# A change to a kernel

A Trainium2 kernel in Tile for eight cores. Each change is traced through the code before it is run; then its result is given, and at the end why.

## The inputs

From the reference program:

~~~python
kernel_name = 'mk_vit_tower_cls_d1_tok_img512_r4_086c2f'
~~~

The reference program's inputs, by name, type and shape, before any split over the cores:

~~~text
x: bfloat16 [64, 2, 104, 104]
cls_tok: bfloat16 [1, 1, 128]
L0_tok_gamma: bfloat16 [10, 104, 104]
L0_tok_beta: bfloat16 [10, 104, 104]
L0_tok_W: bfloat16 [128, 10, 8, 8]
L0_tok_b: bfloat16 [128]
L0_attn_Wq: bfloat16 [128, 128]
L0_attn_Wk: bfloat16 [128, 128]
L0_attn_Wv: bfloat16 [128, 128]
L0_attn_memory0: bfloat16 [128, 128]
L0_ffn_W: bfloat16 [7, 160, 160]
L0_ffn_b: bfloat16 [7, 160]
~~~

## The kernel

This version passes the check below.

~~~python
from concourse import mybir
import concourse.bass as bass
import concourse.tile as tile
import numpy as np
import ml_dtypes
from concourse.replica_groups import logical_to_physical_core_id, CoreAddress, get_dma_mask_from_physical
BF = mybir.dt.bfloat16
F32 = mybir.dt.float32
AL = mybir.AluOpType
AF = mybir.ActivationFunctionType
G = [list(range(8))]
AX = mybir.AxisListType.X
CH = [(0, 4), (4, 7), (7, 11), (11, 13)]
HALF = [(0, 7), (7, 13)]
PIECES = [(0, 4), (4, 7), (7, 13)]
GO = [0, 3, 4, 1, 2]
NPIX = 10.0 * 104 * 104
def input_shard_spec():
    return {}
def _consts():
    bf = ml_dtypes.bfloat16
    ca = np.zeros((128, 288), dtype=bf)
    for p in range(128):
        ca[p, p] = 1
    for s in range(2):
        for b in range(64):
            ca[64 * s + b, 128 + 2 * b + s] = 1
    for g in range(5):
        for c in range(2):
            for s in range(2):
                ca[g * 4 + c * 2 + s, 256 + c * 10 + g * 2 + s] = 1
    cb = np.zeros((128, 976), dtype=bf)
    for q in range(4):
        for k in range(2):
            for s in range(2):
                cb[q * 4 + k * 2 + s, (2 * q + s) * 64:(2 * q + s) * 64 + 64] = 1
    for p in range(128):
        cb[p, 512 + p % 64] = 1
        cb[p, 512 + 64 + p % 64] = 1
    cen = np.eye(128) - 1.0 / 128
    cb[:, 640:768] = cen.astype(bf)
    for b in range(64):
        cb[b, 768 + b] = 1
    cb[:, 832] = 1.0 / 128
    for q in range(4):
        for s in range(2):
            cb[:, 836 + q * 4 + s] = -1
            cb[:, 852 + q * 4 + 2 + s] = 1
    for q in range(16):
        for sx in range(2):
            cb[0, 896 + q * 4 + 2 + sx] = 1
    for c in range(2):
        for i in range(8):
            for j in range(8):
                px = c * 64 + i * 8 + j
                h = 0 if i < 4 else 1
                cb[px, 960 + h] = 1
                if j < 4:
                    cb[px, 960 + 4 + 2 + h] = 1
                else:
                    cb[px, 960 + 8 + 2 + h] = 1
    ct = np.zeros((8, 128, 144), dtype=bf)
    gm = np.ones((8, 128, 5, 13, 2), dtype=bf)
    for r in range(8):
        sr = min(2 * r, 11)
        for s in range(2):
            row = sr + s
            ok = (r <= 5) or (r == 6 and s == 1)
            for half in range(2):
                w = 1.0 if (row == 0 and half == 0) or (row == 12 and half == 1) else 2.0
                ct[r, 64 * s:64 * s + 64, half] = (1 + 2 * w) if ok else 0
                ct[r, 64 * s:64 * s + 64, 2 + half] = -w if ok else 0
            ct[r, 64 * s:64 * s + 64, 4] = 0.0 if ok else 1e30
            for c in range(2):
                for i in range(8):
                    for j in range(8):
                        px = c * 64 + i * 8 + j
                        for g in range(1, 5):
                            down = g >= 3
                            right = g in (2, 4)
                            if down and row == 0 and i < 4:
                                gm[r, px, g, :, s] = 0
                            if (not down) and row == 12 and i >= 4:
                                gm[r, px, g, :, s] = 0
                            if (not right) and j < 4:
                                gm[r, px, g, 0, s] = 0
                            if right and j >= 4:
                                gm[r, px, g, 12, s] = 0
    ct[:, :, 6:136] = gm.reshape(8, 128, 130)
    for r in range(8):
        ct[r, :, 136:136 + r] = 1
    return ca, cb, ct
def kernel(tc, ins, outs):
    nc = tc.nc
    out = outs[0]
    V, S, P, T = nc.vector, nc.scalar, nc.gpsimd, nc.tensor
    ET = mybir.EngineType
    ca_np, cb_np, ct_np = _consts()
    cad = nc.inline_tensor(ca_np, name="cad")
    cbd = nc.inline_tensor(cb_np, name="cbd")
    ctd = nc.inline_tensor(ct_np, name="ctd")
    with tc.sbuf_pool(name="sbuf", bufs=1) as pool, tc.psum_pool(name="pa", bufs=3) as ppa, tc.psum_pool(name="pb", bufs=3) as ppb, tc.psum_pool(name="pm", bufs=2) as pm:
        def sb(shape, dt, name):
            return pool.tile(shape, dt, name=name)
        def A(shape, dt, name):
            return ppa.tile(shape, dt, name=name, tag="a")
        def B(shape, dt, name):
            return ppb.tile(shape, dt, name=name, tag="b")
        def M(shape, dt, name):
            return pm.tile(shape, dt, name=name, tag="m")
        x = ins["x"][:, :, :, :].rearrange("b c i j -> b c (i j)")
        gb_in = [ins[n][:, :, :].rearrange("g i j -> g (i j)") for n in ("L0_tok_gamma", "L0_tok_beta")]
        xs = [sb([128, 8 + 1664 + 8], BF, f"xs{c}") for c in range(2)]
        xm = [t[:, 8:8 + 1664] for t in xs]
        wz = sb([128, 512], BF, "wz")
        gmr = [sb([20, 832], BF, f"gmr{k}") for k in range(2)]
        ca = sb([128, 288], BF, "ca")
        cb = sb([128, 976], BF, "cb")
        ct = sb([128, 144], BF, "ct")
        mi = sb([128, 7, 128], BF, "mi")
        W = sb([128, 640], BF, "W")
        W3 = sb([128, 4, 128], BF, "W3")
        brow = sb([1, 128], BF, "brow")
        ccol = sb([128, 1], BF, "ccol")
        crow = sb([64, 128], BF, "crow")
        wsq = sb([1, 2], F32, "wsq")
        sta = sb([128, 8, 2], F32, "sta")
        Sall = sb([128, 8, 128], BF, "Sall")
        oa = sb([128, 8, 13, 128], BF, "oa")
        o = sb([128, 13, 128], BF, "o")
        GX = {ET.PE, ET.Activation, ET.DVE, ET.Pool, ET.SP}
        def img(c, off, n):
            v = x[:, c, 0:n]
            return bass.AP(v.tensor, v.offset + off, [list(v.ap[0]), [1, n]])
        ncol = len(PIECES)
        with tc.collective(replica_groups=G, shared_outs=[sta[:], Sall[:], oa[:]], sems=2 + 2 * ncol) as cc, tc.manual_schedule(engines=GX):
            sems = cc.sems
            V.memset(xs[0][0:64, 0:424], 0.0)
            V.memset(xs[0][64:128, 0:8], 0.0)
            V.memset(xs[1][64:128, 1256:1680], 0.0)
            V.memset(xs[1][0:64, 1672:1680], 0.0)
            V.memset(xs[1][:, 0:8], 0.0)
            V.memset(xs[0][:, 1672:1680], 0.0)
            V.memset(wz[:], 0.0)
            for arm in tc.SwitchCoreId([ET.SP, ET.Activation], n=128):
                r = arm.logical % 8
                r0 = min(2 * r, 11) * 832
                D = nc.sync.dma_start
                D(out=xm[0][64:128], in_=img(0, r0 + 416, 1664))
                S.dma_start(out=gmr[0][:], in_=gb_in[0][:, r0:r0 + 1664].rearrange("g (s f) -> g s f", s=2))
                if r == 0:
                    D(out=xm[0][0:64, 416:1664], in_=img(0, r0, 1248))
                else:
                    D(out=xm[0][0:64], in_=img(0, r0 - 416, 1664))
                D(out=xm[1][0:64], in_=img(1, r0 - 416, 1664))
                n1 = 1248 if r >= 6 else 1664
                D(out=xm[1][64:128, 0:n1], in_=img(1, r0 + 416, n1))
                D(out=ct[:], in_=ctd[r])
                D(out=W[:], in_=ins["L0_tok_W"][:, :, :, :].rearrange("e c i j -> e (c i j)"))
                D(out=gmr[1][:], in_=gb_in[1][:, r0:r0 + 1664].rearrange("g (s f) -> g s f", s=2))
            P.dma_start(out=ca[:], in_=cad[:])
            nc.sync.dma_start(out=cb[:], in_=cbd[:])
            for i, n in enumerate(["L0_attn_Wq", "L0_attn_Wk", "L0_attn_Wv", "L0_attn_memory0"]):
                nc.sync.dma_start(out=W3[:, (0, 1, 3, 2)[i]], in_=ins[n][:, :])
            P.dma_start(out=crow[:], in_=ins["cls_tok"][0, :, :].broadcast_to([64, 128]))
            gt = sb([128, 5, 16, 2, 2], BF, "gt")
            V.memset(wsq[:], 1.0)
            eps7 = sb([128, 1], F32, "eps7")
            V.memset(eps7[:], 1e-7)
            V.memset(gt[:], 0.0)
            dum = M([128, 512], F32, "dum")
            def warm(n):
                for k in range(n):
                    T.matmul(dum[:], wz[:, 0:128], wz[:], start=True, stop=True)
            warm(7)
            S.activation(wsq[:, 1:2], wsq[:, 0:1], AF.Sqrt)
            ident = ca[:, 0:128]
            perm = ca[:, 128:256]
            selc = [ca[0:20, 256:266], ca[0:20, 266:276]]
            mk = cb[0:16, 0:512].rearrange("p (q b) -> p q b", b=64)
            cen = cb[:, 640:768]
            d64 = cb[:, 768:832]
            o128 = cb[:, 832:833]
            selk = [cb[:, 836:852], cb[:, 852:868]]
            krow = cb[0:1, 896:960]
            wcol = cb[:, 960:972].rearrange("p (k f) -> p k f", k=3)
            pf = sb([128, 8], F32, "pf")
            cf = sb([128, 128], F32, "cf")
            xp = sb([128, 13, 128], BF, "xp")
            xq = [sb([128, 14, 128], BF, f"xq{a}") for a in range(2)]
            def relay(eng, dst, w0, w1, row0, col0, c):
                n = w1 - w0
                base = 8 + row0 * 104 + col0 + 8 * w0
                src = xs[c][:, base:base + 7 * 104 + 8 * n]
                src = bass.AP(src.tensor, src.offset, [list(src.ap[0]), [8, n], [104, 8], [1, 8]])
                d = dst[:, w0:w1, 64 * c:64 * c + 64].rearrange("p w (i j) -> p w i j", i=8)
                (S.copy if eng is S else eng.tensor_copy)(d, src)
            gmx = [sb([20, 13, 64], BF, f"gmx{k}") for k in range(2)]
            def grelay(eng, k):
                eng.tensor_copy(gmx[k][:].rearrange("p w (i j) -> p w i j", j=8), gmr[k][:].rearrange("p (i w j) -> p w i j", i=8, w=13))
            gps = []
            def gtrans(k, gf=None):
                if gf is None:
                    gf = M([128, 160], F32, f"gps{k}")
                g = gf[:, 0:130].rearrange("p (j k) -> p j k", k=10)
                for j in range(13):
                    for c in range(2):
                        T.matmul(g[64 * c:64 * c + 64, j], gmx[k][:, j], selc[c], start=True, stop=True)
                gps.append((g, gf))
            gtm = sb([128, 5, 13, 2], BF, "gtm")
            def gview(k):
                return gps[k][0].rearrange("p j (g s) -> p g j s", s=2)
            st = sb([128, 2, 6], F32, "st")
            sqx = sb([128, 2, 128], BF, "sqx")
            (a0, b0), (a1, b1) = HALF
            grelay(P, 0)
            gtrans(0)
            warm(4)
            cls = sb([128, 64], BF, "cls")
            cst = sb([64, 8], F32, "cst")
            cj = sb([64, 128], F32, "cj")
            accs = sb([128, 2, 4], F32, "accs")
            junk = sb([128, 416], BF, "junk")
            junkv = sb([128, 416], BF, "junkv")
            def accum(k, h):
                S.activation(junk[:], xs[1][:, 424 + 416 * h:840 + 416 * h], (AF.Copy, AF.Square)[k], accum_out=accs[:, k, 2 + h:3 + h])
            for c in range(2):
                relay(V, xp, a0, b0, 4, 0, c)
                relay(V, xq[0], a0, b0 + 1, 0, -4, c)
                relay(V, xq[1], a0, b0 + 1, 8, -4, c)
                if c == 0:
                    relay(V, xp, a1, b1, 4, 0, c)
                    relay(P, xq[0], a1 + 1, b1 + 1, 0, -4, c)
                    relay(P, xq[1], a1 + 1, b1 + 1, 8, -4, c)
                    P.dma_start(out=brow[:], in_=ins["L0_tok_b"][:].unsqueeze(0))
                else:
                    relay(P, xp, a1, b1, 4, 0, c)
                    relay(P, xq[0], a1 + 1, b1 + 1, 0, -4, c)
                    relay(P, xq[1], a1 + 1, b1 + 1, 8, -4, c)
                if c == 1:
                    accum(1, 0)
                    accum(1, 1)
                    S.activation(sqx[:, 0:2], xp[:, 0:13:12], AF.Square)
                for h in range(2):
                    v = xs[c][:, 424 + 416 * h:840 + 416 * h]
                    i = 2 * c + h
                    if c == 0:
                        V.tensor_scalar(junkv[:], v, 1.0, 0.0, AL.mult, AL.add, accum_out=accs[:, 0, i:i + 1])
                    if c == 0:
                        S.activation(junk[:], v, AF.Square, accum_out=accs[:, 1, i:i + 1])
                if c == 0:
                    S.copy(gt[:, :, 0:13, 0, :], gview(0))
            V.tensor_tensor(gtm[:], gview(0), ct[:, 6:136].rearrange("p (g j s) -> p g j s", g=5, s=2), AL.mult)
            V.tensor_copy(pf[:], ct[:, 0:8])
            grelay(P, 1)
            P.dma_start(out=ccol[:], in_=ins["cls_tok"][0, :, :].rearrange("o e -> e o"), allow_slow_non_contiguous=True)
            gx = sb([128, 5, 13, 64, 2], BF, "gx")
            def trans(h, al, which, d):
                a, b = HALF[h]
                n = b - a
                if which == 0:
                    d[0] = al([128, n, 64, 2], BF, f"pe{h}")
                    for k in range(n):
                        T.matmul(d[0][:, k], xp[:, a + k], perm, is_transpose=True)
                else:
                    q = which - 1
                    d[which] = al([128, n + 1, 64, 2], BF, f"p{q}{h}")
                    for k in range(n + 1):
                        T.matmul(d[which][:, k], xq[q][:, a + k], perm, is_transpose=True)
            def srcs(h, d):
                n = HALF[h][1] - HALF[h][0]
                return [d[0][:, 0:n], d[2][:, 0:n], d[2][:, 1:n + 1], d[1][:, 0:n], d[1][:, 1:n + 1]]
            def gam(h, srcs, g):
                a, b = HALF[h]
                V.tensor_tensor(gx[:, g, a:b], srcs[g], gtm[:, g, a:b].unsqueeze(2).broadcast_to([128, b - a, 64, 2]), AL.mult)
            SS = sb([128, 2, 2, 128], BF, "SS")
            cv = [None] * 4
            def conv(c, al, gs):
                a, b = CH[c]
                if cv[c] is None:
                    cv[c] = al([128, b - a, 128], F32, f"cv{c}")
                for g in gs:
                    T.matmul(cv[c][:].rearrange("p j t -> p (j t)"), WT[:, g], gx[:, g, a:b].rearrange("p j b s -> p j s b"), start=(g == GO[0]), stop=False)
            d0, d1 = {}, {}
            WT = sb([128, 5, 128], BF, "WT")
            WX = sb([128, 2, 128], BF, "WX")
            MP = sb([128, 2, 128], BF, "MP")
            P0cT = MP[:, 1]
            MM = sb([128, 2, 128], BF, "MM")
            McT, Mc = MM[:, 0], MM[:, 1]
            WvT = sb([128, 128], BF, "WvT")
            Y = sb([128, 2, 128], BF, "Y")
            Y2 = sb([128, 128], BF, "Y2")
            GT = sb([128, 64], BF, "GT")
            GB = sb([16, 4, 128], BF, "GB")
            vcl = sb([1, 128], BF, "vcl")
            ucl = sb([128, 64], BF, "ucl")
            scl = sb([128, 128], BF, "scl")
            ocl = sb([64, 128], BF, "ocl")
            h2c = sb([64, 128], F32, "h2c")
            ch = sb([64, 4], F32, "ch")
            cjk = sb([64, 128], F32, "cjk")
            tot = sb([128, 2], F32, "tot")
            ms = sb([128, 10], F32, "ms")
            dg = sb([128, 2, 64], BF, "dg")
            srow = sb([16, 64], BF, "srow")
            St = sb([16, 8, 64], BF, "St")
            trans(0, A, 0, d0)
            wps = M([128, 5, 128], BF, "wps")
            for g in range(5):
                T.matmul(wps[:, g], W[:, 128 * g:128 * g + 128], ident, is_transpose=True)
            trans(0, A, 1, d0)
            trans(0, A, 2, d0)
            s0 = srcs(0, d0)
            S.copy(WT[:], wps[:])
            accum(0, 0)
            trans(1, B, 0, d1)
            tx = M([128, 2, 2, 128], F32, "tx")
            for q in range(2):
                T.matmul(tx[:, 0, q], xp[:, 12 * q], ident, start=True, stop=True)
            for q in range(2):
                T.matmul(tx[:, 1, q], sqx[:, q], ident, start=True, stop=True)
            S.copy(SS[:], tx[:])
            accum(0, 1)
            trans(1, B, 1, d1)
            for g in GO:
                gam(0, s0, g)
            conv(0, A, GO[0:3])
            gtile = M([128, 160], F32, "gps1")
            sf = gtile[:, 130:138].rearrange("p (k f) -> p k f", k=2)
            for k in range(2):
                for q in range(2):
                    T.matmul(sf[:, k], SS[:, k, q], wcol[:, q + 1], start=(q == 0), stop=(q == 1))
            tps = M([128, 2, 128], BF, "tps")
            T.matmul(tps[:, 0], W3[:, 2], ident, is_transpose=True)
            T.matmul(tps[:, 1], W3[:, 3], ident, is_transpose=True)
            S.copy(WX[:], tps[:])
            S.activation(cj[:], crow[:], AF.Copy, scale=1.0 / 128, accum_out=cst[:, 2:3])
            S.activation(cj[:], crow[:], AF.Square, accum_out=cst[:, 1:2])
            V.tensor_tensor(st[:, :, 4:6], sf[:, :, 2:4], pf[:, 2:4].unsqueeze(1).broadcast_to([128, 2, 2]), AL.mult)
            V.tensor_tensor(st[:, :, 0:4].rearrange("p k (c h) -> p k c h", c=2), accs[:].rearrange("p k (c h) -> p k c h", c=2), pf[:, 0:2].unsqueeze(1).unsqueeze(1).broadcast_to([128, 2, 2, 2]), AL.mult)
            sp = sb([128, 2], F32, "sp")
            V.tensor_reduce(sp[:], st[:], AX, AL.add)
            P.tensor_scalar(cf[:], cb[:, 512:640], 1.0 / NPIX, None, AL.mult)
            cc.remote_dma_broadcast_einops(sta[:], sp[:], remote_sem=sems[0], repeat="R p f -> S p R f")
            trans(1, B, 2, d1)
            gtrans(1, gtile)
            s1 = srcs(1, d1)
            S.copy(gt[:, :, 0:13, 1, :], gview(1))
            conv(1, A, GO[0:3])
            P.tensor_tensor(cst[:, 4:5], cst[:, 2:3], cst[:, 2:3], AL.mult)
            P.tensor_scalar(cst[:, 3:4], cst[:, 1:2], 1.0 / 128, 1e-5, AL.mult, AL.add)
            P.tensor_tensor(cst[:, 5:6], cst[:, 3:4], cst[:, 4:5], AL.subtract)
            for g in GO[0:3]:
                gam(1, s1, g)
            P.tensor_copy(cls[:], ccol[:].broadcast_to([128, 64]))
            GTp = M([128, 64], F32, "GTp")
            for g in range(5):
                T.matmul(GTp[:], WT[:, g], gt[:, g].rearrange("p j k s -> p (j k s)"), start=(g == 0), stop=False)
            T.matmul(GTp[:], brow[:], krow, start=False, stop=True)
            S.copy(GT[:], GTp[:])
            cc.wait_inc(sems[0], 16, acquire=[sta[:]])
            V.tensor_reduce(tot[:], sta[:].rearrange("p r k -> p k r"), AX, AL.add)
            gam(1, s1, GO[3])
            gam(1, s1, GO[4])
            sps = M([128, 512], F32, "sps")
            def fill(k):
                for _ in range(k):
                    T.matmul(sps[:, 320:512], wz[:, 0:128], wz[:, 0:192], start=True, stop=True)
            T.matmul(sps[:, 0:2], cf[:], tot[:], start=True, stop=True)
            S.copy(ms[:, 0:1], sps[:, 0:1])
            S.activation(ms[:, 8:9], sps[:, 0:1], AF.Square)
            S.activation(ms[:, 2:3], sps[:, 1:2], AF.Identity, bias=eps7[:])
            S.activation(ms[:, 1:2], ms[:, 8:9], AF.Sqrt, bias=ms[:, 2:3], scale=-1.0)
            P.tensor_scalar(dg[:, 0], d64, ms[:, 0:1], None, AL.mult)
            V.tensor_scalar(dg[:, 1], d64, ms[:, 1:2], None, AL.mult)
            conv(0, A, GO[3:5])
            GBp = M([16, 4, 128], BF, "GBp")
            for c, (a, b) in enumerate(CH):
                T.matmul(GBp[:, c], GT[:, 4 * a:4 * a + 16], ident, is_transpose=True)
            conv(1, A, GO[3:4])
            V.tensor_tensor(ms[:, 3:4], ms[:, 1:2], ms[:, 1:2], AL.mult)
            V.scalar_tensor_tensor(ms[:, 5:6], ms[:, 3:4], 1e-5, pf[:, 4:5], AL.mult, AL.add)
            for k in range(2):
                T.matmul(sps[0:16, 64:128], selk[k], dg[:, k], start=(k == 0), stop=(k == 1))
            S.copy(srow[:], sps[0:16, 64:128])
            conv(1, A, GO[4:5])
            S.copy(GB[:], GBp[:])
            conv(2, A, GO[0:3])
            V.tensor_tensor(St[:], mk, srow[:].unsqueeze(1).broadcast_to([16, 8, 64]), AL.mult)
            V.reciprocal(ms[:, 7:8], ms[:, 3:4])
            V.reciprocal(cst[:, 5:6], cst[:, 5:6])
            P.tensor_scalar(cst[:, 6:7], cst[:, 5:6], 64.0, None, AL.mult)
            epc = ms[:, 5:6]
            hX = sb([128, 13, 128], BF, "hX")
            Ux = sb([128, 13, 128], BF, "Ux")
            sq = sb([128, 13, 128], BF, "sq")
            ht = sb([128, 13, 128], BF, "ht")
            hz = sb([128, 13, 128], BF, "hz")
            vv = sb([128, 13, 128], BF, "vv")
            t1 = sb([128, 13], F32, "t1")
            t2 = sb([128, 13], F32, "t2")
            e2 = sb([128, 13], F32, "e2")
            vs = sb([128, 13], F32, "vs")
            rsd = sb([128, 13], F32, "rsd")
            zd = sb([128, 13], F32, "zd")
            St_b = sb([128, 128], BF, "St_b")
            T0b = sb([128, 128], BF, "T0b")
            def corr(c):
                n = CH[c][1] - CH[c][0]
                T.matmul(cv[c][:].rearrange("p j t -> p (j t)"), GB[:, c], St[:, 0:2 * n], start=False, stop=True)
            corr(0)
            corr(1)
            mps = M([128, 2, 128], F32, "mps")
            T.matmul(mps[:, 0], W3[:, 0], W3[:, 1], start=True, stop=True)
            T.matmul(mps[:, 1], W3[:, 0], WX[:, 0], start=True, stop=True)
            conv(2, A, GO[3:5])
            corr(2)
            stb = B([128, 512], F32, "stb")
            stp = stb[:, 0:26].rearrange("p (k j) -> p k j", k=2)
            vp = [None] * 4
            tp = [None] * 2
            def tok(c):
                a, b = CH[c]
                for j in range(a, b):
                    T.matmul(tp[c // 2][:, j - CH[c // 2 * 2][0]], hX[:, j], ident, is_transpose=True)
                for j in range(a, b):
                    T.matmul(vp[c][:, j - a], hX[:, j], WvT[:], start=True, stop=True)
            def stats(c):
                a, b = CH[c]
                for j in range(a, b):
                    T.matmul(sps[:, 448 + j:449 + j], hX[:, j], o128, start=True, stop=True)
                for j in range(a, b):
                    T.matmul(stp[:, 1, j:j + 1], sq[:, j], o128, start=True, stop=True)
            def chain(a, b):
                S.activation(t1[:, a:b], stp[:, 0, a:b], AF.Square)
                V.scalar_tensor_tensor(t2[:, a:b], stp[:, 1, a:b], epc, t1[:, a:b], AL.add, AL.subtract)
                V.reciprocal(vs[:, a:b], t2[:, a:b])
            def vsc(c):
                a, b = CH[c]
                V.tensor_tensor(vv[:, a:b], vp[c][:], vs[:, a:b].unsqueeze(2).broadcast_to([128, b - a, 128]), AL.mult)
            def hte(eng, c):
                a, b = CH[c]
                q0 = CH[c // 2 * 2][0]
                (S.copy if eng is S else V.tensor_copy)(ht[:, a:b], tp[c // 2][:, a - q0:b - q0])
            def tacc(c):
                a, b = CH[c]
                for j in range(a, b):
                    T.matmul(Tp[:, 0:128], ht[:, j], vv[:, j], start=(j == 0), stop=(j == 12))
            def uproj(c, al):
                a, b = CH[c]
                up = al([128, b - a, 128], F32, f"up{c}")
                T.matmul(up[:].rearrange("p j t -> p (j t)"), McT, hX[:, a:b].rearrange("p j t -> p (j t)"), start=True, stop=True)
                return up
            def hxe(eng, c):
                a, b = CH[c]
                (S.copy if eng is S else V.tensor_copy)(hX[:, a:b], cv[c][:])
            def sqe(eng, c):
                a, b = CH[c]
                if eng is S:
                    S.activation(sq[:, a:b], cv[c][:], AF.Square)
                else:
                    eng.tensor_tensor(sq[:, a:b], hX[:, a:b], hX[:, a:b], AL.mult)
            pos = [None] * 4
            offm = {}
            scal = [A, A, A]
            def scores(grps, eng):
                ncols = sum((CH[c][1] - CH[c][0] - jj) * 64 for c, jj in grps)
                nm = f"{grps[0][0]}_{grps[0][1]}"
                scp = A([128, ncols], F32, f"scp{nm}")
                scs = sb([128, ncols], BF, f"scs{nm}")
                off = 0
                for c, jj in grps:
                    a, b = CH[c]
                    n = b - a
                    w = (n - jj) * 64
                    for s in range(2):
                        T.matmul(scp[64 * s:64 * s + 64, off:off + w], hX[:, a + jj, 64 * s:64 * s + 64], Ux[:, a + jj:b, 64 * s:64 * s + 64], start=True, stop=True)
                    for q in range(jj, n):
                        offm[(c, jj, q)] = (scs, off + 64 * (q - jj))
                    off += w
                (S.copy if eng is S else V.tensor_copy)(scs[:], scp[:])
            def fbase(c):
                a, b = CH[c]
                for j in range(b - a):
                    for s in range(2):
                        rhs = D[:, c - 1, s] if c else T0b[:]
                        if c or s:
                            T.matmul(pos[c][64 * s:64 * s + 64, j], Ux[:, a + j, 64 * s:64 * s + 64], rhs, start=False, stop=False)
            def apply_(c):
                a, b = CH[c]
                for j in range(b - a):
                    for jj in range(j + 1):
                        scs, off = offm[(c, jj, j)]
                        for s in range(2):
                            T.matmul(pos[c][64 * s:64 * s + 64, j], scs[64 * s:64 * s + 64, off:off + 64], vv[64 * s:64 * s + 64, a + jj], start=False, stop=False)
            def resid(c, al):
                a, b = CH[c]
                pos[c] = al([128, b - a, 128], F32, f"po{c}")
                T.matmul(pos[c][:].rearrange("p j t -> p (j t)"), ident, hz[:, a:b].rearrange("p j t -> p (j t)"), start=True, stop=False)
            Pb = sb([128, 128], BF, "Pb")
            bn = sb([128, 13, 6], F32, "bn")
            f = sb([128, 8, 13], F32, "f")
            sm = sb([128, 13, 2], F32, "sm")
            def pfin(c):
                a, b = CH[c]
                for j in range(b - a):
                    T.matmul(pos[c][:, j], hX[:, a + j], Pb[:], start=False, stop=(j == b - a - 1))
            def bstat(c):
                a, b = CH[c]
                return [lambda j=j: V.bn_stats(bn[:, j], pos[c][:, j - a]) for j in range(a, b)]
            def small(a, b):
                q = slice(a, b)
                return [
                    lambda: V.tensor_tensor(f[:, 1, q], bn[:, q, 1], bn[:, q, 4], AL.subtract),
                    lambda: V.tensor_tensor(sm[:, q], bn[:, q, 1:3], bn[:, q, 4:6], AL.add),
                    lambda: V.scalar_tensor_tensor(f[:, 1, q], f[:, 1, q], 32.0, f[:, 1, q], AL.mult, AL.mult),
                    lambda: V.tensor_tensor(f[:, 3, q], sm[:, q, 1], e2[:, q], AL.add),
                    lambda: V.tensor_tensor(f[:, 3, q], f[:, 3, q], f[:, 1, q], AL.add),
                    lambda: V.reciprocal(f[:, 3, q], f[:, 3, q]),
                    lambda: S.activation(f[:, 4, q], f[:, 3, q], AF.Sqrt, scale=128.0)]
            def small2(a, b):
                q = slice(a, b)
                return [
                    lambda: V.scalar_tensor_tensor(f[:, 5, q], sm[:, q, 0], -0.5, f[:, 4, q], AL.mult, AL.mult),
                    lambda: V.tensor_tensor(f[:, 4, q], f[:, 4, q], rsd[:, q], AL.add)]
            def fin(c, engs):
                a, b = CH[c]
                for j in range(len(engs)):
                    if engs[j] is None:
                        continue
                    A_, B_ = f[:, 4, a + j:a + j + 1], f[:, 5, a + j:a + j + 1]
                    if engs[j] is S:
                        S.activation(o[:, a + j], pos[c][:, j], AF.Identity, bias=B_, scale=A_)
                    else:
                        V.tensor_scalar(o[:, a + j], pos[c][:, j], A_, B_, AL.mult, AL.add)
            def run(*ls):
                ls = [list(l) for l in ls]
                while any(ls):
                    for l in ls:
                        if l:
                            l.pop(0)()
            def chain0(a, b):
                V.tensor_copy(t1[:, a:b], stp[:, 0, a:b])
                V.scalar_tensor_tensor(t1[:, a:b], t1[:, a:b], -1.0, t1[:, a:b], AL.mult, AL.mult)
            def chain(a, b):
                V.scalar_tensor_tensor(t2[:, a:b], stp[:, 1, a:b], epc, t1[:, a:b], AL.add, AL.add)
                V.reciprocal(vs[:, a:b], t2[:, a:b])
            def means(c):
                for j in range(*CH[c]):
                    T.matmul(sps[:, 448 + j:449 + j], hX[:, j], o128, start=True, stop=True)
            def sqs(c):
                for j in range(*CH[c]):
                    T.matmul(stp[:, 1, j:j + 1], sq[:, j], o128, start=True, stop=True)
            def hzv(a, b):
                V.tensor_tensor(hz[:, a:b], ht[:, a:b], zd[:, a:b].unsqueeze(2).broadcast_to([128, b - a, 128]), AL.mult)
            hxe(S, 0)
            S.copy(Y[:], mps[:])
            hxe(S, 1)
            hxe(S, 2)
            sqe(V, 0)
            sqe(V, 1)
            sqe(V, 2)
            conv(3, B, GO)
            corr(3)
            mp2 = M([128, 3, 128], F32, "mp2")
            T.matmul(mp2[:, 0], Y[:, 0], cen, start=True, stop=True)
            T.matmul(mp2[:, 1], cen, Y[:, 1], start=True, stop=True)
            T.matmul(mp2[:, 2], cen, WX[:, 1], start=True, stop=True)
            for c in range(3):
                means(c)
            hxe(S, 3)
            S.activation(WvT[:], mp2[:, 2], AF.Copy, scale=0.01)
            S.copy(Y2[:], mp2[:, 0])
            for c in range(3):
                sqs(c)
            tp[0] = A([128, 7, 128], BF, "tpA")
            vp[0] = A([128, 4, 128], F32, "vp0")
            vp[1] = A([128, 3, 128], F32, "vp1")
            sqe(V, 3)
            for j in range(0, 7):
                T.matmul(tp[0][:, j], hX[:, j], ident, is_transpose=True)
            means(3)
            sqs(3)
            S.activation(t1[:], sps[:, 448:461], AF.Square)
            S.copy(P0cT, mp2[:, 1])
            V.scalar_tensor_tensor(t2[:], stp[:, 1], epc, t1[:], AL.add, AL.subtract)
            V.reciprocal(vs[:], t2[:])
            for j in range(0, 4):
                T.matmul(vp[0][:, j], hX[:, j], WvT[:], start=True, stop=True)
            vsc(0)
            mp3 = M([128, 2, 128], F32, "mp3")
            T.matmul(mp3[:, 0], Y2[:], cen, start=True, stop=True)
            T.matmul(mp3[:, 1], cen, Y2[:], start=True, stop=True)
            T.matmul(sps[0:1, 128:256], ccol[:], WvT[:], start=True, stop=True)
            S.copy(ht[:, 0:7], tp[0][:])
            S.copy(MM[:], mp3[:])
            P.tensor_tensor(mi[:], Mc.unsqueeze(1).broadcast_to([128, 7, 128]), ct[:, 136:143].unsqueeze(2).broadcast_to([128, 7, 128]), AL.mult)
            S.activation(vcl[:], sps[0:1, 128:256], AF.Copy, scale=cst[0:1, 6:7])
            for j in range(4, 7):
                T.matmul(vp[1][:, j - 4], hX[:, j], WvT[:], start=True, stop=True)
            vsc(1)
            tp[1] = B([128, 6, 128], BF, "tpB")
            vp[2] = B([128, 4, 128], F32, "vp2")
            vp[3] = stb[:, 256:512].rearrange("p (j e) -> p j e", j=2)
            for j in range(7, 13):
                T.matmul(tp[1][:, j - 7], hX[:, j], ident, is_transpose=True)
            T.matmul(sps[:, 256:320], McT, cls[:], start=True, stop=True)
            T.matmul(sps[:, 320:448], crow[0:1], vcl[:], start=True, stop=True)
            for j in range(7, 11):
                T.matmul(vp[2][:, j - 7], hX[:, j], WvT[:], start=True, stop=True)
            for j in range(11, 13):
                T.matmul(vp[3][:, j - 11], hX[:, j], WvT[:], start=True, stop=True)
            S.copy(ht[:, 7:13], tp[1][:])
            V.tensor_copy(scl[:], sps[:, 320:448])
            V.tensor_copy(ucl[:], sps[:, 256:320])
            vsc(2)
            for j in (11, 12):
                S.activation(vv[:, j], vp[3][:, j - 11], AF.Copy, scale=vs[:, j:j + 1])
            Tp = M([128, 512], F32, "Tp")
            def tfill(k):
                for _ in range(k):
                    T.matmul(Tp[:, 128:512], wz[:, 0:128], wz[:, 0:384], start=False, stop=False)
            D = sb([128, 4, 2, 128], BF, "D")
            def facc(s, c):
                for j in range(*CH[c]):
                    T.matmul(Fp[s][:, c], ht[64 * s:64 * s + 64, j], vv[64 * s:64 * s + 64, j], start=(j == CH[c][0]), stop=(j == CH[c][1] - 1), skip_group_check=True)
            tacc(0)
            up0 = uproj(0, A)
            V.tensor_copy(Ux[:, 0:4], up0[:])
            S.activation(zd[:], t2[:], AF.Sqrt, scale=ms[:, 7:8])
            for j in range(7, 13):
                P.tensor_scalar(hz[:, j], ht[:, j], zd[:, j:j + 1], None, AL.mult)
            tacc(1)
            Fp = [M([128, 4, 128], F32, "Fp0")]
            facc(0, 0)
            facc(0, 1)
            tacc(2)
            tacc(3)
            S.copy(St_b[:], Tp[:, 0:128])
            cc.remote_dma_broadcast_einops(Sall[:], St_b[:], remote_sem=sems[1], repeat="R p f -> S p R f")
            scores([(0, 0), (0, 1)], S)
            facc(0, 2)
            facc(0, 3)
            S.copy(D[:, :, 0], Fp[0][:])
            hzv(0, 4)
            scores([(0, 2), (0, 3)], V)
            V.tensor_tensor(D[:, 1, 0], D[:, 0, 0], D[:, 1, 0], AL.add)
            V.tensor_tensor(D[:, 2, 0], D[:, 1, 0], D[:, 2, 0], AL.add)
            V.tensor_tensor(T0b[:], D[:, 2, 0], D[:, 3, 0], AL.add)
            S.activation(cst[:, 7:8], cst[:, 5:6], AF.Sqrt)
            resid(0, B)
            up1 = uproj(1, A)
            S.copy(Ux[:, 4:7], up1[:])
            apply_(0)
            fbase(0)
            scores([(1, 0), (1, 1), (1, 2)], S)
            V.tensor_scalar(e2[:], t2[:], 1.28e-3, None, AL.mult)
            hzv(4, 7)
            pxp = M([128, 128], F32, "pxp")
            T.matmul(pxp[:], Mc, scl[:], start=True, stop=False)
            T.matmul(pxp[:], ident, P0cT, start=False, stop=False)
            cc.wait_inc(sems[1], 16, acquire=[Sall[:]])
            for k in range(7):
                T.matmul(pxp[:], mi[:, k], Sall[:, k], start=False, stop=(k == 6))
            S.copy(Pb[:], pxp[:])
            pfin(0)
            run(bstat(0))
            Fp.append(A([128, 3, 128], F32, "Fp1"))
            for c in range(3):
                facc(1, c)
            up2 = uproj(2, A)
            S.copy(D[:, 0:3, 1], Fp[1][:])
            S.copy(Ux[:, 7:11], up2[:])
            P.tensor_tensor(D[:, 0, 1], D[:, 0, 1], T0b[:], AL.add)
            P.tensor_tensor(D[:, 1, 1], D[:, 0, 1], D[:, 1, 1], AL.add)
            P.tensor_tensor(D[:, 2, 1], D[:, 1, 1], D[:, 2, 1], AL.add)
            S.activation(rsd[:], vs[:], AF.Sqrt)
            resid(1, B)
            apply_(1)
            run(small(0, 4))
            run(small2(0, 4))
            fin(0, [S, S, S, S])
            up3 = uproj(3, A)
            V.tensor_copy(Ux[:, 11:13], up3[:])
            fbase(1)
            pfin(1)
            scores([(2, 0), (2, 1)], V)
            run(bstat(1))
            scores([(2, 2), (2, 3), (3, 0), (3, 1)], V)
            cp2 = M([64, 128], F32, "cp2")
            T.matmul(cp2[:], cls[:], P0cT, start=True, stop=False)
            T.matmul(cp2[:], ucl[:], scl[:], start=False, stop=True)
            V.scalar_tensor_tensor(h2c[:], cp2[:], cst[:, 7:8], crow[:], AL.mult, AL.add)
            resid(2, B)
            fbase(2)
            apply_(2)
            pfin(2)
            run(small(4, 7))
            run(bstat(2))
            run(small2(4, 7))
            fin(1, [S, S, S])
            resid(3, A)
            fbase(3)
            apply_(3)
            pfin(3)
            run(bstat(3))
            run(small(7, 13))
            cb6 = sb([64, 6], F32, "cb6")
            V.bn_stats(cb6[:], h2c[:])
            V.bn_aggr(ch[:, 0:2], cb6[:])
            run(small2(7, 13))
            fin(2, [S, S, S, S])
            P.tensor_scalar(ch[:, 1:2], ch[:, 1:2], 1e-5, None, AL.add)
            V.reciprocal(ch[:, 1:2], ch[:, 1:2])
            fin(3, [V, V])
            S.activation(ch[:, 2:3], ch[:, 1:2], AF.Sqrt)
            outv = out[:, :, :]
            V.tensor_scalar(ch[:, 3:4], ch[:, 0:1], ch[:, 2:3], None, AL.mult)
            V.tensor_scalar(ch[:, 2:3], ch[:, 2:3], 1.0, None, AL.add)
            V.tensor_scalar(ocl[:], h2c[:], ch[:, 2:3], ch[:, 3:4], AL.mult, AL.subtract)
            for arm in tc.SwitchCoreId([ET.Pool, ET.SP], n=128):
                me = arm.logical % 8
                base = arm.logical - me
                tgt = logical_to_physical_core_id(base, 0)
                if me == 0:
                    cc.wait_entry_barrier(synchronizes=[oa[:]])
                    def store(eng, src, r0, r1, a, b):
                        if r0 == 6:
                            eng.dma_start(out=outv[:, 157 + a:157 + b, :], in_=src[64:128, a:b])
                            return
                        ov = outv[:, 0:1, :]
                        dims = [[13 * 128, 2], [170 * 128, 64]]
                        if r1 > r0 + 1:
                            dims.append([26 * 128, r1 - r0])
                        dst = bass.AP(ov.tensor, ov.offset + (1 + 26 * r0 + a) * 128, dims + [[1, (b - a) * 128]])
                        eng.dma_start(out=dst, in_=src)
                    def own(k):
                        a, b = PIECES[k]
                        store(nc.sync, o[:, a:b].rearrange("p t e -> p (t e)"), 0, 1, a, b)
                    own(0)
                    own(1)
                    for k, (a, b) in enumerate(PIECES):
                        for far in range(2):
                            rs = [1, 2, 3] if not far else [4, 5, 6]
                            tot_inc = 0
                            for r in rs:
                                m = get_dma_mask_from_physical(logical_to_physical_core_id(base + r, 0), tgt)
                                tot_inc += bin(m).count("1")
                            cc.wait_inc(sems[2 + 2 * k + far], tot_inc, acquire=[oa[:, rs[0]:rs[-1] + 1, a:b]])
                            for r in rs:
                                store(P if r in (3, 5, 6) else nc.sync, oa[:, r] if r == 6 else oa[:, r, a:b].rearrange("p t e -> p (t e)"), r, r + 1, a, b)
                        if k == 0:
                            own(2)
                    nc.sync.dma_start(out=outv[:, 0, :], in_=ocl[:])
                elif me <= 6:
                    far = 1 if me >= 4 else 0
                    myp = logical_to_physical_core_id(arm.logical, 0)
                    pa = CoreAddress.from_physical(tgt)
                    mask = get_dma_mask_from_physical(myp, tgt)
                    for k, (a, b) in enumerate(PIECES):
                        cc.remote_dma(oa[:, me, a:b], o[:, a:b], remote_sem=sems[2 + 2 * k + far], pid=pa.pnc, routing_id=pa.rid, dma_engine_mask=mask)
~~~

## The check

Each version is built for the chip and then run in the instruction-level simulator with its race detector on. The run must end, and the outputs must be finite and agree with the reference within bounds. A version can fail by a data race, a semaphore race, a deadlock, NaN or inf, wrong values, a read of memory that it has not written, or a refusal by the build. The simulator fills memory that was never written with NaN and refuses most reads of bytes that still belong to an earlier tile. Tile gives a tile its slot at its first write; tiles of one tag take their slots in the order in which the code first writes them, while other ready work may be reordered; a deadlock over slots is found when the kernel is built.

## Change 1, to the kernel above

~~~diff
--- before.py
+++ after.py
@@ -567,60 +567,53 @@
             T.matmul(mp2[:, 0], Y[:, 0], cen, start=True, stop=True)
             T.matmul(mp2[:, 1], cen, Y[:, 1], start=True, stop=True)
             T.matmul(mp2[:, 2], cen, WX[:, 1], start=True, stop=True)
-            for c in range(3):
+            for c in range(4):
                 means(c)
             hxe(S, 3)
             S.activation(WvT[:], mp2[:, 2], AF.Copy, scale=0.01)
             S.copy(Y2[:], mp2[:, 0])
-            for c in range(3):
+            S.activation(t1[:], sps[:, 448:461], AF.Square)
+            sqe(V, 3)
+            for c in range(4):
                 sqs(c)
+            V.scalar_tensor_tensor(t2[:], stp[:, 1], epc, t1[:], AL.add, AL.subtract)
+            V.reciprocal(vs[:], t2[:])
             tp[0] = A([128, 7, 128], BF, "tpA")
             vp[0] = A([128, 4, 128], F32, "vp0")
             vp[1] = A([128, 3, 128], F32, "vp1")
-            sqe(V, 3)
-            for j in range(0, 7):
-                T.matmul(tp[0][:, j], hX[:, j], ident, is_transpose=True)
-            means(3)
-            sqs(3)
-            S.activation(t1[:], sps[:, 448:461], AF.Square)
-            S.copy(P0cT, mp2[:, 1])
-            V.scalar_tensor_tensor(t2[:], stp[:, 1], epc, t1[:], AL.add, AL.subtract)
-            V.reciprocal(vs[:], t2[:])
             for j in range(0, 4):
                 T.matmul(vp[0][:, j], hX[:, j], WvT[:], start=True, stop=True)
             vsc(0)
+            for j in range(0, 7):
+                T.matmul(tp[0][:, j], hX[:, j], ident, is_transpose=True)
+            S.copy(P0cT, mp2[:, 1])
+            S.copy(ht[:, 0:7], tp[0][:])
             mp3 = M([128, 2, 128], F32, "mp3")
             T.matmul(mp3[:, 0], Y2[:], cen, start=True, stop=True)
             T.matmul(mp3[:, 1], cen, Y2[:], start=True, stop=True)
-            T.matmul(sps[0:1, 128:256], ccol[:], WvT[:], start=True, stop=True)
-            S.copy(ht[:, 0:7], tp[0][:])
-            S.copy(MM[:], mp3[:])
-            P.tensor_tensor(mi[:], Mc.unsqueeze(1).broadcast_to([128, 7, 128]), ct[:, 136:143].unsqueeze(2).broadcast_to([128, 7, 128]), AL.mult)
-            S.activation(vcl[:], sps[0:1, 128:256], AF.Copy, scale=cst[0:1, 6:7])
             for j in range(4, 7):
                 T.matmul(vp[1][:, j - 4], hX[:, j], WvT[:], start=True, stop=True)
             vsc(1)
+            S.copy(MM[:], mp3[:])
+            P.tensor_tensor(mi[:], Mc.unsqueeze(1).broadcast_to([128, 7, 128]), ct[:, 136:143].unsqueeze(2).broadcast_to([128, 7, 128]), AL.mult)
             tp[1] = B([128, 6, 128], BF, "tpB")
             vp[2] = B([128, 4, 128], F32, "vp2")
             vp[3] = stb[:, 256:512].rearrange("p (j e) -> p j e", j=2)
             for j in range(7, 13):
                 T.matmul(tp[1][:, j - 7], hX[:, j], ident, is_transpose=True)
-            T.matmul(sps[:, 256:320], McT, cls[:], start=True, stop=True)
-            T.matmul(sps[:, 320:448], crow[0:1], vcl[:], start=True, stop=True)
+            S.copy(ht[:, 7:13], tp[1][:])
             for j in range(7, 11):
                 T.matmul(vp[2][:, j - 7], hX[:, j], WvT[:], start=True, stop=True)
             for j in range(11, 13):
                 T.matmul(vp[3][:, j - 11], hX[:, j], WvT[:], start=True, stop=True)
-            S.copy(ht[:, 7:13], tp[1][:])
-            V.tensor_copy(scl[:], sps[:, 320:448])
-            V.tensor_copy(ucl[:], sps[:, 256:320])
             vsc(2)
-            for j in (11, 12):
-                S.activation(vv[:, j], vp[3][:, j - 11], AF.Copy, scale=vs[:, j:j + 1])
+            vsc(3)
+            T.matmul(sps[0:1, 128:256], ccol[:], WvT[:], start=True, stop=True)
+            S.activation(vcl[:], sps[0:1, 128:256], AF.Copy, scale=cst[0:1, 6:7])
+            S.activation(zd[:], t2[:], AF.Sqrt, scale=ms[:, 7:8])
+            for j in range(7, 13):
+                P.tensor_scalar(hz[:, j], ht[:, j], zd[:, j:j + 1], None, AL.mult)
             Tp = M([128, 512], F32, "Tp")
-            def tfill(k):
-                for _ in range(k):
-                    T.matmul(Tp[:, 128:512], wz[:, 0:128], wz[:, 0:384], start=False, stop=False)
             D = sb([128, 4, 2, 128], BF, "D")
             def facc(s, c):
                 for j in range(*CH[c]):
@@ -628,92 +621,94 @@
             tacc(0)
             up0 = uproj(0, A)
             V.tensor_copy(Ux[:, 0:4], up0[:])
-            S.activation(zd[:], t2[:], AF.Sqrt, scale=ms[:, 7:8])
-            for j in range(7, 13):
-                P.tensor_scalar(hz[:, j], ht[:, j], zd[:, j:j + 1], None, AL.mult)
             tacc(1)
-            Fp = [M([128, 4, 128], F32, "Fp0")]
-            facc(0, 0)
-            facc(0, 1)
+            T.matmul(sps[:, 256:320], McT, cls[:], start=True, stop=True)
+            T.matmul(sps[:, 320:448], crow[0:1], vcl[:], start=True, stop=True)
+            S.copy(ucl[:], sps[:, 256:320])
+            S.copy(scl[:], sps[:, 320:448])
             tacc(2)
             tacc(3)
             S.copy(St_b[:], Tp[:, 0:128])
             cc.remote_dma_broadcast_einops(Sall[:], St_b[:], remote_sem=sems[1], repeat="R p f -> S p R f")
+            hzv(0, 4)
             scores([(0, 0), (0, 1)], S)
-            facc(0, 2)
-            facc(0, 3)
+            Fp = [M([128, 4, 128], F32, "Fp0")]
+            for c in range(4):
+                facc(0, c)
             S.copy(D[:, :, 0], Fp[0][:])
-            hzv(0, 4)
             scores([(0, 2), (0, 3)], V)
+            resid(0, B)
+            up1 = uproj(1, A)
+            S.copy(Ux[:, 4:7], up1[:])
             V.tensor_tensor(D[:, 1, 0], D[:, 0, 0], D[:, 1, 0], AL.add)
             V.tensor_tensor(D[:, 2, 0], D[:, 1, 0], D[:, 2, 0], AL.add)
             V.tensor_tensor(T0b[:], D[:, 2, 0], D[:, 3, 0], AL.add)
-            S.activation(cst[:, 7:8], cst[:, 5:6], AF.Sqrt)
-            resid(0, B)
-            up1 = uproj(1, A)
-            S.copy(Ux[:, 4:7], up1[:])
             apply_(0)
             fbase(0)
+            up2 = uproj(2, A)
+            V.tensor_copy(Ux[:, 7:11], up2[:])
             scores([(1, 0), (1, 1), (1, 2)], S)
-            V.tensor_scalar(e2[:], t2[:], 1.28e-3, None, AL.mult)
-            hzv(4, 7)
+            up3 = uproj(3, A)
+            V.tensor_copy(Ux[:, 11:13], up3[:])
             pxp = M([128, 128], F32, "pxp")
             T.matmul(pxp[:], Mc, scl[:], start=True, stop=False)
             T.matmul(pxp[:], ident, P0cT, start=False, stop=False)
+            V.tensor_scalar(e2[:], t2[:], 1.28e-3, None, AL.mult)
+            hzv(4, 7)
             cc.wait_inc(sems[1], 16, acquire=[Sall[:]])
             for k in range(7):
                 T.matmul(pxp[:], mi[:, k], Sall[:, k], start=False, stop=(k == 6))
             S.copy(Pb[:], pxp[:])
             pfin(0)
-            run(bstat(0))
             Fp.append(A([128, 3, 128], F32, "Fp1"))
             for c in range(3):
                 facc(1, c)
-            up2 = uproj(2, A)
             S.copy(D[:, 0:3, 1], Fp[1][:])
-            S.copy(Ux[:, 7:11], up2[:])
             P.tensor_tensor(D[:, 0, 1], D[:, 0, 1], T0b[:], AL.add)
             P.tensor_tensor(D[:, 1, 1], D[:, 0, 1], D[:, 1, 1], AL.add)
             P.tensor_tensor(D[:, 2, 1], D[:, 1, 1], D[:, 2, 1], AL.add)
-            S.activation(rsd[:], vs[:], AF.Sqrt)
+            run(bstat(0))
+            run(small(0, 4)[:-1])
             resid(1, B)
             apply_(1)
-            run(small(0, 4))
+            scores([(2, 0), (2, 1)], S)
+            scores([(2, 2), (2, 3), (3, 0), (3, 1)], S)
+            S.activation(cst[:, 7:8], cst[:, 5:6], AF.Sqrt)
+            S.activation(rsd[:], vs[:], AF.Sqrt)
+            run(small(0, 4)[-1:])
             run(small2(0, 4))
             fin(0, [S, S, S, S])
-            up3 = uproj(3, A)
-            V.tensor_copy(Ux[:, 11:13], up3[:])
             fbase(1)
             pfin(1)
-            scores([(2, 0), (2, 1)], V)
             run(bstat(1))
-            scores([(2, 2), (2, 3), (3, 0), (3, 1)], V)
+            run(small(4, 7))
             cp2 = M([64, 128], F32, "cp2")
             T.matmul(cp2[:], cls[:], P0cT, start=True, stop=False)
             T.matmul(cp2[:], ucl[:], scl[:], start=False, stop=True)
-            V.scalar_tensor_tensor(h2c[:], cp2[:], cst[:, 7:8], crow[:], AL.mult, AL.add)
             resid(2, B)
             fbase(2)
             apply_(2)
             pfin(2)
-            run(small(4, 7))
-            run(bstat(2))
-            run(small2(4, 7))
-            fin(1, [S, S, S])
             resid(3, A)
             fbase(3)
             apply_(3)
             pfin(3)
+            b2 = bstat(2)
+            run(b2[:2])
+            run(small2(4, 7))
+            fin(1, [S, S, S])
+            run(b2[2:])
             run(bstat(3))
             run(small(7, 13))
+            V.scalar_tensor_tensor(h2c[:], cp2[:], cst[:, 7:8], crow[:], AL.mult, AL.add)
+            run(small2(7, 13))
+            fin(2, [S, S, S, S])
+            fin(3, [V, V])
             cb6 = sb([64, 6], F32, "cb6")
             V.bn_stats(cb6[:], h2c[:])
             V.bn_aggr(ch[:, 0:2], cb6[:])
-            run(small2(7, 13))
-            fin(2, [S, S, S, S])
-            P.tensor_scalar(ch[:, 1:2], ch[:, 1:2], 1e-5, None, AL.add)
+            V.tensor_scalar(ch[:, 1:2], ch[:, 1:2], 1e-5, None, AL.add)
             V.reciprocal(ch[:, 1:2], ch[:, 1:2])
-            fin(3, [V, V])
             S.activation(ch[:, 2:3], ch[:, 1:2], AF.Sqrt)
             outv = out[:, :, :]
             V.tensor_scalar(ch[:, 3:4], ch[:, 0:1], ch[:, 2:3], None, AL.mult)
~~~

### Trace

1. Hunks, in order.
 - The means loop becomes `range(4)`, ahead of `hxe(S, 3)`. It touches hX and sps columns 448:461.
 - The t1 Square and `sqe(V, 3)` come earlier, the sqs loop becomes `range(4)`, and t2/vs follow.
 - vp0 is written before tpA (tag a). The P0cT and ht copies precede mp3 (tag m).
 - MM and mi move after vsc(1). The cls products on sps[:, 256:448] move after tacc(1).
 - `vsc(3)` replaces two ScalarE activations. zd and hz 7:13 move before Tp. `tfill` is deleted.
 - ucl and scl are copied by ScalarE. Fp0, up1, up2, up3, Fp1 and the scores groups are reordered.
 - `small(0, 4)` is split, and bstat(2) is split. h2c moves later, and the `ch` epsilon add moves from GpSimd to VectorE.

2. Means hunk. `means(c)` runs `T.matmul(sps[:, 448 + j:449 + j], hX[:, j], o128, ...)` for j in `range(*CH[c])`, and CH is [(0,4),(4,7),(7,11),(11,13)].
 - c=0: j=0..3. The writer is `hxe(S, 0)`, earlier in the code.
 - c=1: j=4..6, written by `hxe(S, 1)`. c=2: j=7..10, written by `hxe(S, 2)`.
 - c=3: j=11 and 12. The writer of hX[:, 11:13] is `hxe(S, 3)`, which does `S.copy(hX[:, 11:13], cv[3][:])`. In the new text that line stands after the loop.

3. Question: does some other line fill hX[:, 11:13] first? hX is created by `hX = sb([128, 13, 128], BF, "hX")`. No memset of it exists, and its only writers are the four `hxe` calls. Chunk 3 has one call. In the old text `means(3)` came after both `hxe(S, 3)` and `sqe(V, 3)`; now the only producer is behind the consumer.

4. Question: could dependency tracking make the matmul wait for the copy? Tile derives dependencies from the order of accesses in the code. A read followed by a write is a write-after-read edge, so `hxe(S, 3)` waits for means(3), not the reverse. The region is also under `tc.manual_schedule(engines=GX)` with PE and Activation listed. No edge turns the pair round, so the two matmuls of c=3 load hX[:, 11] and hX[:, 12], 2 × 256 bytes in each partition, before any write.

5. What follows from it. The bytes hold the NaN fill, hX being a bufs=1 SBUF tile with its own name. Therefore sps[:, 459:461] becomes NaN, `S.activation(t1[:], sps[:, 448:461], AF.Square)` makes t1[:, 11:13] NaN, and t2 and vs inherit it for those columns. vv[:, 11:13] goes NaN through vsc(3), and tacc(3) puts it into Tp and the broadcast. The first event is the read of unwritten memory; the NaN is its consequence.

6. sqs hunk. `sqe(V, 3)` computes hX[:, 11:13] squared after `hxe(S, 3)`, and `sqs(c)` for c=3 comes after it. sq[:, 11:13] is thus written before it is read. Only the mean part is out of order.

7. Could the build stop earlier, on a slot cycle? Tag a, 3 slots: vp0, tpA and vp1 take the slots of cv0, cv1 and cv2, whose last readers `hxe(S, 0..2)` stand earlier.
 - up0 needs vp0 released by vsc(0), which is earlier. scp0_0 needs tpA, copied by `S.copy(ht[:, 0:7], tp[0][:])`. scp0_2 needs vp1, read by vsc(1).
 - up1, up2, scp1_0, up3 and Fp1 each follow the evacuation of the tile three places before. Example: up2 needs scp0_0, copied to scs earlier, and Fp1 needs up2, copied by `V.tensor_copy(Ux[:, 7:11], up2[:])`.
 - scp2_0, scp2_2 and po3 follow the copies of scp1_0, up3 and Fp1. Every release precedes its claim in the text, so there is no cycle.

8. Tag b, 3 slots: stb, cv3 and tpB, with vp2 taking cv3's slot after `hxe(S, 3)`. po0, po1 and po2 come after vsc(3), vsc(2) and the ht copy, which free stb, vp2 and tpB.

9. Tag m, 2 slots: sps holds one. mp2 gives way to mp3 after `S.copy(P0cT, mp2[:, 1])`, which now precedes mp3. Tp follows `S.copy(MM[:], mp3[:])`. Fp0 takes the slot of sps, whose last reads, the ucl and scl copies, stand before it. pxp follows St_b. cp2 follows the D copy from Fp0. These all resolve.

10. Moved reads. McT is written by the MM copy before the sps[:, 256:320] product. vcl is written before `crow[0:1], vcl[:]`. zd reads t2, written earlier, and ht[:, 7:13] is copied before hz uses it. Ux[:, 11:13] precedes scores (3,0). e2 precedes `small(0, 4)`, and `small2(0, 4)` follows rsd. h2c reads cp2 and cst[:, 7:8], both ready. These are covered.

11. New operands. `vsc(3)` gives VectorE one PSUM input, vp[3] at [128, 2, 128], and one SBUF input, so the Trainium skill's limit of one PSUM tensor input per VectorE instruction is kept. ScalarE copies of sps from PSUM are legal. The `ch` add on VectorE has SBUF operands only. Semaphore counts are untouched: sems[1] is still met by 16, and the tail loop is unchanged.

12. Weighing. Slots, operands and semaphores hold. The certain fault, on every schedule, is `means(3)` reading hX[:, 11:13] ahead of its only writer `hxe(S, 3)`. NaN in t1 and later is the downstream sign of it. The forecast is a failure by a read of memory never written.

Verdict before the run: it reads memory that it has not written, or goes out of bounds (chance of passing: 3 in 100).

### Result

The version read memory that it had not written, or went out of bounds.

~~~text
concourse.bass_interp.WorkerFailure: Worker process crashed during simulation: 1 (exit code 1), 2 (exit code 1), 3 (exit code 1), 4 (exit code 1), 5 (exit code 1), 6 (exit code 1), 7 (exit code 1), 8 (exit code 1)
Worker 1 raised RuntimeError: Attempt to read data for sbuf tensor hX_1450 (id: 66) accessed memory that's uninitialized
(The other workers' errors are in this exception's `raised`, and on stderr.)
~~~

## Trying a fix

Steps 2 to 5 found this fault: the uninitialized `hX_1450` (id 66, Worker 1) is the `hX` whose columns 11:13 `means(3)` reads too early. A repair can put `hxe(S, 3)` before the widened loop; `corr(3)` already stands ahead, so `range(4)` can stay.

~~~diff
--- before.py
+++ after.py
@@ -568,7 +568,7 @@
             T.matmul(mp2[:, 1], cen, Y[:, 1], start=True, stop=True)
             T.matmul(mp2[:, 2], cen, WX[:, 1], start=True, stop=True)
+            hxe(S, 3)
             for c in range(4):
                 means(c)
-            hxe(S, 3)
             S.activation(WvT[:], mp2[:, 2], AF.Copy, scale=0.01)
             S.copy(Y2[:], mp2[:, 0])
~~~

In the code, all 13 columns of `hX` are then written before any mean is taken, so `t1`, `t2` and `vs` are finite. The copy needs only `cv3`, completed by `corr(3)`, and adds no tile, semaphore count or slot claim. The old fault could hide one in the reordered tail, but the claims on tags a, b and m each follow the needed last read. A pass is likely. Chance of passing: 88 in 100.

The patched version passed the check.

The pass confirms that `hxe(S, 3)` ahead of the loop supplies the bytes that `means(3)` reads; the patched version was not run on a chip. The patch cures the fault and gives up no part of the change: `range(4)` stays, and so does ScalarE's own order, with `hxe(S, 3)` still before the `WvT` copy. The other hunks passed together; none was tested alone, so none is proven separately.

## Why change 1 failed

Tile takes dependencies from the order of accesses in the code, so a write placed after a read waits for that read and cannot feed it. The rule comes from the code's order and the run bears it out. Before the change, `means(3)` stood on its own after `hxe(S, 3)`.

A chip would be harmed too (not run): the two matmuls would load whatever SBUF held, and `vsc(3)` and `tacc(3)` would carry that into the broadcast state.

The trace in hindsight. The forecast was right. Steps 2 to 4 decided it and hold: one writer for the last chunk, and a write-after-read edge that keeps it behind the matmuls.

The NaN chain of step 5 was not seen, because the simulator stopped at the read.

The trace named no second fault, and none appeared. The slot orders of steps 7 to 9, the moved reads of step 10 and the operands of step 11 are the same in the patched version, so its pass supports them in the simulator.

To carry over. When a loop over chunks is widened or its last trip is moved earlier, find the writer of the last chunk's bytes and confirm that it stands before that trip's read in the code, since a later write only waits for the read.
